# A change to a kernel

A Trainium2 kernel in raw Bass. Each change is traced through the code before it is run; then its result is given, and at the end why.

## The inputs

From the reference program:

~~~python
kernel_name = 'mk_conv_attn_hybrid_d2_conv_nhwc256_76ab5a'
~~~

The reference program's inputs, by name, type and shape:

~~~text
x: float32 [2, 64, 64, 256]
L0_conv_W_lk: float32 [256, 256]
L0_conv_W_rk: float32 [256, 256]
L0_conv_W_lv: float32 [256, 256]
L0_conv_W_rv: float32 [256, 256]
L0_conv_W_out: float32 [256, 256]
L0_conv_ln_agg_g: float32 [256]
L0_conv_ln_agg_b: float32 [256]
L0_conv_W1: float32 [256, 512]
L0_conv_b1: float32 [512]
L0_conv_W2: float32 [512, 256]
L0_conv_b2: float32 [256]
L0_conv_ln2_g: float32 [256]
L0_conv_ln2_b: float32 [256]
L1_attn_Wq: float32 [256, 256]
L1_attn_bq: float32 [256]
L1_attn_Wk: float32 [256, 256]
L1_attn_bk: float32 [256]
L1_attn_Wv: float32 [256, 256]
L1_attn_bv: float32 [256]
L1_ffn_U_i: float32 [256, 256]
L1_ffn_V_i: float32 [256, 256]
L1_ffn_b_i: float32 [256]
L1_ffn_U_f: float32 [256, 256]
L1_ffn_V_f: float32 [256, 256]
L1_ffn_b_f: float32 [256]
L1_ffn_U_c: float32 [256, 256]
L1_ffn_V_c: float32 [256, 256]
L1_ffn_b_c: float32 [256]
L1_ffn_U_o: float32 [256, 256]
L1_ffn_V_o: float32 [256, 256]
L1_ffn_b_o: float32 [256]
~~~

## The kernel

This version passes the check below. Parts that the changes do not touch are left out, as marked.

~~~python
from contextlib import ExitStack
import numpy as np
import concourse.bass as bass
# ... lines 4 to 9 stand in the diff
P = 128
B, N, D = 2, 64, 256
H = 8
DK = D // H
G = 2
HG = H // G
T = N * N
KT = D // P
LN_EPS = 1e-5
class Phase:
    def __init__(self, nc, stack, name):
        self.nc, self.stack, self.name, self.sems = nc, stack, name, []
        stack.callback(self.clear)
    def clear(self):
        with self.nc.Block() as block:
            @block.sync
            def _(sp):
                for sem in self.sems:
                    sp.sem_clear(sem)
    def sb(self, name, shape, dtype=F32):
        return self.stack.enter_context(self.nc.sbuf_tensor(f"{self.name}_{name}", shape, dtype))
    def ps(self, name, shape):
        return self.stack.enter_context(self.nc.psum_tensor(f"{self.name}_{name}", shape, F32))
    def sem(self, name):
# ... lines 34 to 45 stand in the diff
    with ExitStack() as stack:
        ph = Phase(nc, stack, f"sc{b}")
        ident = ph.sb("ident", [P, P])
        wlk = ph.sb("wlk", [P, KT, D])
        wrk = ph.sb("wrk", [P, KT, D])
        lkT = ph.sb("lkT", [P, G, T])
        rkT = ph.sb("rkT", [P, G, T])
        BLK = 512
        NBLK = T // BLK
        with ExitStack() as inner:
# ... lines 56 to 58 left out
            psT = pj.ps("psT", [P, KT, BLK])
            psP = pj.ps("psP", [P, 2 * G, BLK])
            w_in = pj.sem("w_in")
            x_in = [pj.sem(f"x_in{s}") for s in range(2)]
            turned = pj.sem("turned")
# ... lines 64 to 66 left out
            start_at_head(nc, [turned, xT_done, projected, stored])
            with nc.Block() as block:
                @block.sync
                def _(sp):
                    sp.dma_start(ident[:, :], ident_d).then_inc(w_in, 16)
                    sp.dma_start(wlk[:, :, :], k_rows(w_lk)).then_inc(w_in, 16)
                    sp.dma_start(wrk[:, :, :], k_rows(w_rk)).then_inc(w_in, 16)
                    xb = x[b].rearrange("x a d -> (x a) d")
                    with sp.Fori(0, NBLK // 2) as i:
                        for s in range(2):
                            n = i * 2 + s
                            sp.wait_ge(turned, HEAD + n - 1)
                            sp.dma_start(xin[:, s], xb[bass.ds(n * BLK, BLK), :].rearrange("(t p) d -> p t d", p=P)).then_inc(x_in[s], 16)
                @block.tensor
                def _(pe):
                    pe.wait_ge(w_in, 48)
                    with pe.Fori(0, NBLK // 2) as i:
                        for s in range(2):
# ... lines 85 to 87 left out
                            for k in range(KT):
                                for t in range(BLK // P):
                                    mm = pe.transpose(psT[:, k, t * P:(t + 1) * P], xin[:, s, t, k * P:(k + 1) * P], ident[:, :])
                            mm.then_inc(turned, 1)
                            pe.wait_ge(xT_done, HEAD + n + 1)
                            for j in range(2 * G):
                                w, g = (wlk, wrk)[j // G], j % G
                                pe.wait_ge(stored, HEAD + (n - 1) * (2 * G) + j + 1)
                                for k in range(KT):
                                    mm = pe.matmul(psP[:, j, :], w[:, k, g * P:(g + 1) * P], xT[:, s, k, :], start=(k == 0), stop=(k == KT - 1))
                                mm.then_inc(projected, 1)
                @block.scalar
                def _(act):
                    with act.Fori(0, NBLK // 2) as i:
                        for s in range(2):
                            n = i * 2 + s
                            act.wait_ge(turned, HEAD + n + 1)
                            act.wait_ge(projected, HEAD + (n - 1) * (2 * G))
                            nc.scalar.copy(xT[:, s], psT[:, :, :]).then_inc(xT_done, 1)
                @block.vector
                def _(dve):
                    with dve.Fori(0, NBLK // 2) as i:
                        for s in range(2):
                            n = i * 2 + s
                            for j in range(2 * G):
                                dst = (lkT, rkT)[j // G]
                                dve.wait_ge(projected, HEAD + n * (2 * G) + j + 1)
                                nc.vector.tensor_copy(dst[:, j % G, bass.ds(n * BLK, BLK)], psP[:, j, :]).then_inc(stored, 1)
        with ExitStack() as inner:
# ... lines 117 to 134 left out
            shifted = sm.sem("shifted")
# ... lines 136 to 145 left out
            with nc.Block() as block:
                @block.gpsimd
                def _(pool):
                    with pool.Fori(0, NA // 2) as i:
                        for s in range(2):
                            n = i * 2 + s
                            pool.wait_ge(scored, HEAD + n - 1)
                            for g in range(G):
                                nc.gpsimd.tensor_copy(lks[:, s, g], lk_v[:, g, bass.ds(n * AB, AB), :]).then_inc(lk_cut, 1)
                @block.tensor
                def _(pe):
                    with pe.Fori(0, NA // 2) as i:
                        for s in range(2):
# ... lines 159 to 162 left out
                            for a in range(AB):
                                for g in range(G):
                                    for h in range(HG):
                                        r = slice(h * DK, (h + 1) * DK)
                                        mm = pe.matmul(psS[g * N:(g + 1) * N, s, h, a * N:(a + 1) * N], lks[r, s, g, a, :], rks[r, s, g, a, :],
                                                       start=True, stop=True, tile_position=(h * DK, g * N))
                            mm.then_inc(scored, 1)
# ... lines 170 to 221 left out
def mix_phase(nc, b, x, w_lv, w_rv, ident_d, sel_d, mask_d, att, o_d):
    with ExitStack() as stack:
        ph = Phase(nc, stack, f"mx{b}")
        ident = ph.sb("ident", [P, P])
# ... lines 226 to 231 left out
        with ExitStack() as inner:
            rp = Phase(nc, inner, f"rp{b}")
            psT = rp.ps("psT", [P, 2, 512])
            psR = rp.ps("psR", [P, 2, 512])
            w_in = rp.sem("w_in")
            x_in = [rp.sem(f"x_in{s}") for s in range(2)]
            turned = rp.sem("turned")
# ... lines 239 to 256 left out
                    def turn(n, s, i):
                        pe.wait_ge(x_in[s], i * 32 + 32)
                        pe.wait_ge(xT_done, HEAD + n - 1)
                        for k in range(KT):
                            mm = pe.transpose(psT[:, s, k * P:(k + 1) * P], xin[:, s, k * P:(k + 1) * P], ident[:, :])
                        mm.then_inc(turned, 1)
# ... lines 263 to 293 left out
        with ExitStack() as inner:
            mp = Phase(nc, inner, f"mp{b}")
            YB = 8
            NYB = N // YB
            ZS = 4
# ... lines 299 to 303 left out
            Z = mp.sb("Z", [P, ZS, YB, D])
            cut = mp.sb("cut", [P, 2, 4, D])
            oS = mp.sb("oS", [P, 2, D])
            psT = mp.ps("psT", [P, 512])
# ... lines 308 to 313 left out
            zeroed = mp.sem("zeroed")
            psO_clear = mp.sem("psO_clear")
            turned = mp.sem("turned")
# ... lines 317 to 336 left out
                    def load(n, s):
                        sp.wait_ge(turned, HEAD + n - 1)
                        sp.dma_start(xin[:, s, :], x[b, bass.ds(n * 2, 2)].rearrange("x a d -> (x a) d")).then_inc(x_in[s], 16)
                        sp.wait_ge(gathered, HEAD + (n - 1) * NQ)
                        for c in range(2):
                            sp.dma_start(pair[c * N:(c + 1) * N, s, c], att[b, bass.ds(n * 2 + c, 1)].rearrange("o a (h y) -> (o a) h y", y=N)).then_inc(a_in[s], 16)
# ... lines 343 to 356 left out
                    def turn(n, s, r):
                        pe.wait_ge(x_in[s], r * 16 + 16)
                        pe.wait_ge(xT_done, HEAD + n)
                        for k in range(KT):
                            mm = pe.transpose(psT[:, k * P:(k + 1) * P], xin[:, s, k * P:(k + 1) * P], ident[:, :])
                        mm.then_inc(turned, 1)
# ... lines 363 to 388 left out
                    def step(n, s, r, first=False, last=False):
                        for c in range(NQ):
                            if c == 0:
                                pe.wait_ge(a_in[s], r * 32 + 32)
                            mix(n, s, c)
                            if c > 0:
                                gather(n, c - 1)
                            elif not first:
                                gather(n - 1, NQ - 1)
                            if c == 1 and not last:
                                turn(n + 1, 1 - s, r + s)
                            if c == 2 and not last:
                                lv(n + 1, 1 - s)
                        if last:
                            gather(n, NQ - 1)
# ... lines 404 to 436 left out
                    def step(n, s, r, first=False, last=False):
                        cut_heads(n, 0)
                        if not first:
                            keep_o(n - 1, 1 - s, r)
                        cut_heads(n, 1)
                        if not last:
                            keep_xT(n + 1, 1 - s)
                        cut_heads(n, 2)
                        if not last:
                            keep_lv(n + 1, 1 - s)
                        cut_heads(n, 3)
# ... lines 448 to 488 left out
        ph = Phase(nc, stack, "de")
        ident = ph.sb("ident", [P, P])
# ... lines 491 to 498 left out
        hT = ph.sb("hT", [P, 2, KT, P])
# ... lines 500 to 518 left out
        w_in = ph.sem("w_in")
# ... lines 520 to 569 left out
                def turn(dst, src, blocks, done):
                    for k in range(blocks):
                        mm = pe.transpose(dst[:, k * P:(k + 1) * P], src[:, k * P:(k + 1) * P], ident[:, :])
                    mm.then_inc(done, 1)
                def product(dst, lhsT, w, blocks, done):
                    for k in range(blocks):
                        mm = pe.matmul(dst, lhsT[:, k, :], w[:, k, :], start=(k == 0), stop=(k == blocks - 1))
                    mm.then_inc(done, 1)
# ... lines 578 to 701 left out
def attention_phase(nc, b, t_d, xlT_d, wqT, bq, wkT, bk, wvT, bv, ident_d, t2_d):
    NT = T // P
    BLK = 512
    NBLK = T // BLK
    KB = BLK // P
    with ExitStack() as stack:
        ph = Phase(nc, stack, f"at{b}")
        ident = ph.sb("ident", [P, P])
# ... lines 710 to 720 left out
            w_in = pj.sem("w_in")
# ... lines 722 to 778 left out
        with ExitStack() as inner:
# ... lines 780 to 782 left out
            S = ap.sb("S", [P, 2, NBLK, BLK])
# ... lines 784 to 790 left out
            tin = ap.sb("tin", [P, 2, D])
            t2 = ap.sb("t2", [P, 2, D])
            psS = ap.ps("psS", [P, 4, BLK])
            psT = ap.ps("psT", [P, 2, BLK])
# ... lines 795 to 802 left out
            shifted = ap.sem("shifted")
            exped = ap.sem("exped")
            turned = ap.sem("turned")
# ... lines 806 to 820 left out
            with nc.Block() as block:
                @block.sync
                def _(sp):
                    def load(n, s):
                        sp.wait_ge(added, HEAD + n - 1)
                        sp.dma_start(tin[:, s, :], t_d[b, bass.ds(n * P, P), :]).then_inc(t_in[s], 16)
                    def save(n, s):
                        sp.wait_ge(added, HEAD + n + 1)
                        sp.dma_start(t2_d[b, bass.ds(n * P, P), :], t2[:, s, :]).then_inc(t2_out[s], 16)
# ... lines 830 to 847 left out
                def _(pe):
                    def score(n, s, c):
# ... lines 850 to 852 left out
                        for k in range(KT):
                            mm = pe.matmul(psS[:, c % 4, :], qs[:, s, k, :], kT[:, k, c * BLK:(c + 1) * BLK], start=(k == 0), stop=(k == KT - 1))
                        mm.then_inc(scored, 1)
                    def turn(n, s, c):
                        pe.wait_ge(exped, HEAD + n * C + c + 1)
                        pe.wait_ge(pT_kept, HEAD + n * C + c - 1)
                        for t in range(KB):
                            mm = pe.transpose(psT[:, c % 2, t * P:(t + 1) * P], S[:, s, c, t * P:(t + 1) * P], ident[:, :])
                        mm.then_inc(turned, 1)
                    def weigh(n, s, c):
# ... lines 863 to 865 left out
                        for t in range(KB):
                            mm = pe.matmul(psO[:, s, 0:D], pT[:, c % 2, t, :], v[:, c * KB + t, :],
                                           start=(c == 0 and t == 0), stop=(c == C - 1 and t == KB - 1))
                        mm.then_inc(weighed, 1)
                    def body(n, s, r, ahead):
                        for step in range(C + 4):
                            if ahead and step < C:
                                score(n + 1, 1 - s, step)
                            if 3 <= step < C + 3:
                                turn(n, s, step - 3)
                            if 4 <= step:
                                weigh(n, s, step - 4)
# ... lines 878 to 881 left out
                def _(act):
# ... lines 883 to 890 left out
                    def body(n, s, r, ahead):
                        exponent(n, s, 0)
                        for c in range(C):
                            if c + 1 < C:
                                exponent(n, s, c + 1)
                            if ahead:
                                keep(n + 1, 1 - s, c)
# ... lines 898 to 901 left out
                def _(dve):
                    def most(n, s, c):
                        dve.wait_ge(kept, HEAD + n * C + c + 1)
                        nc.vector.tensor_reduce(mx[:, s, c:c + 1], S[:, s, c, :], AX_X, ALU.max).then_inc(maxed, 1)
                    def bias(n, s):
# ... lines 907 to 909 left out
                        nc.vector.tensor_scalar(shift[:, s, :], top[:, s, :], -SCALE, None, ALU.mult).then_inc(shifted, 1)
                    def keep_pT(n, s, c):
                        dve.wait_ge(turned, HEAD + n * C + c + 1)
                        dve.wait_ge(weighed, HEAD + n * C + c - 1)
                        nc.vector.tensor_copy(pT[:, c % 2], psT[:, c % 2, :].rearrange("p (t q) -> p t q", t=KB)).then_inc(pT_kept, 1)
                    def finish(n, s, r):
                        nc.vector.tensor_reduce(den[:, s, :], part[:, s, :], AX_X, ALU.add).then_inc(summed, 1)
# ... lines 917 to 920 left out
                        dve.wait_ge(t_in[s], r * 16 + 16)
                        dve.wait_ge(t2_out[s], HEAD + r * 16)
                        nc.vector.scalar_tensor_tensor(out=t2[:, s, :], in0=psO[:, s, 0:D], scalar=rden[:, s, :], in1=tin[:, s, :],
                                                       op0=ALU.mult, op1=ALU.add).then_inc(added, 1)
                    def body(n, s, r, ahead):
                        for step in range(C + 3):
                            if ahead and step < C:
                                most(n + 1, 1 - s, step)
                                if step == C - 1:
                                    bias(n + 1, 1 - s)
                            if step >= 3:
                                keep_pT(n, s, step - 3)
                        finish(n, s, r)
# ... lines 934 to 937 left out
def gates_phase(nc, t2_d, u, bg, ident_d, xg_d):
    NT = B * T // P
    GW = 3 * D
    with ExitStack() as stack:
        ph = Phase(nc, stack, "ga")
        ident = ph.sb("ident", [P, P])
# ... lines 944 to 946 left out
        tin = ph.sb("tin", [P, 2, D])
        xl = ph.sb("xl", [P, 2, D])
        xT = ph.sb("xT", [P, 2, KT, P])
        xg = ph.sb("xg", [P, 2, GW])
# ... lines 951 to 954 left out
        psT = ph.ps("psT", [P, 2, 512])
        psG = ph.ps("psG", [P, 2, 1024])
        w_in, eps_set, passed = ph.sem("w_in"), ph.sem("eps_set"), ph.sem("passed")
        t_in = [ph.sem(f"t_in{s}") for s in range(2)]
        g_out = [ph.sem(f"g_out{s}") for s in range(2)]
        stated, aggregated, rooted, inverted, normed, turned, xT_kept, made, biased = (
            ph.sem(n) for n in "stated aggregated rooted inverted normed turned xT_kept made biased".split())
        start_at_head(nc, [stated, aggregated, rooted, inverted, normed, turned, xT_kept, made, biased] + g_out)
        loads = [(ident[:, :], ident_d)] + [(w[:, :, j * D:(j + 1) * D], k_rows(u[j])) for j in range(3)] + [
            (bias[:, j * D:(j + 1) * D], bg[j].rearrange("(o n) -> o n", o=1).broadcast_to([P, D])) for j in range(3)]
        def iterations(eng, body):
            for i in range(4):
                body(i, i % 2, i // 2, lambda k, i=i: i - 2 * k >= 0)
            with eng.Fori(2, NT // 2) as r:
                for s in range(2):
                    body(r * 2 + s, s, r, lambda k: True)
            for i in range(NT, NT + 4):
                body(i, i % 2, i // 2, lambda k, i=i: i - 2 * k < NT)
        with nc.Block() as block:
            @block.sync
            def _(sp):
                for dst, src in loads:
                    sp.dma_start(dst, src).then_inc(w_in, 16)
                def body(i, s, r, live):
                    if live(0):
                        sp.wait_ge(normed, HEAD + i - 1)
                        sp.dma_start(tin[:, s, :], t2_d.rearrange("b t d -> (b t) d")[bass.ds(i * P, P), :]).then_inc(t_in[s], 16)
                    if live(2):
                        n = i - 4
                        sp.wait_ge(biased, HEAD + n + 1)
                        sp.dma_start(xg_d.rearrange("b t d -> (b t) d")[bass.ds(n * P, P), :], xg[:, s, :]).then_inc(g_out[s], 16)
                iterations(sp, body)
# ... lines 987 to 989 left out
            def _(pe):
                def body(i, s, r, live):
                    if live(1):
# ... lines 993 to 995 left out
                        for k in range(KT):
                            mm = pe.transpose(psT[:, s, k * P:(k + 1) * P], xl[:, s, k * P:(k + 1) * P], ident[:, :])
                        mm.then_inc(turned, 1)
                    if live(2):
# ... lines 1000 to 1002 left out
                        for lo, hi in ((0, 512), (512, GW)):
                            for k in range(KT):
                                mm = pe.matmul(psG[:, s, lo:hi], xT[:, s, k, :], w[:, k, lo:hi], start=(k == 0), stop=(k == KT - 1))
                        mm.then_inc(made, 1)
                pe.wait_ge(w_in, 16 * len(loads))
                iterations(pe, body)
            @block.scalar
            def _(act):
                def body(i, s, r, live):
                    if live(0):
                        act.wait_ge(aggregated, HEAD + i + 1)
                        nc.scalar.activation(std[:, s, :], mv[:, s, 1:2], ACT.Sqrt, bias=eps[:, :]).then_inc(rooted, 1)
                    if live(1):
                        n = i - 2
                        act.wait_ge(turned, HEAD + n + 1)
                        act.wait_ge(made, HEAD + n - 1)
                        nc.scalar.copy(xT[:, s], psT[:, s, 0:D].rearrange("p (k t) -> p k t", k=KT)).then_inc(xT_kept, 1)
                act.wait_ge(eps_set, 1)
                iterations(act, body)
            @block.vector
            def _(dve):
                def body(i, s, r, live):
                    if live(0):
                        dve.wait_ge(t_in[s], r * 16 + 16)
                        nc.vector.bn_stats(stats[:, s, :], tin[:, s]).then_inc(stated, 1)
                        dve.wait_ge(stated, HEAD + i + 1)
                        dve.sem_inc(passed, 1)
                        nc.vector.bn_aggr(mv[:, s, :], stats[:, s, :]).then_inc(aggregated, 1)
                    if live(2):
                        n = i - 4
                        dve.wait_ge(made, HEAD + n + 1)
                        dve.wait_ge(g_out[s], HEAD + (r - 2) * 16)
                        nc.vector.tensor_tensor(xg[:, s, :], psG[:, s, 0:GW], bias[:, :], ALU.add).then_inc(biased, 1)
                    if live(0):
                        dve.wait_ge(rooted, HEAD + i + 1)
                        nc.vector.reciprocal(rstd[:, s, :], std[:, s, :]).then_inc(inverted, 1)
                        dve.wait_ge(inverted, HEAD + i + 1)
                        dve.wait_ge(turned, HEAD + i - 1)
                        nc.vector.tensor_scalar(xl[:, s, :], tin[:, s, :], mv[:, s, 0:1], rstd[:, s, :], ALU.subtract, ALU.mult).then_inc(normed, 1)
                nc.vector.memset(eps[:, :], LN_EPS).then_inc(eps_set, 1)
# ... lines 1043 to 1281 stand in the diff
    mask = np.zeros((P, H), np.float32)
    for j in range(4):
        for xx in range(2):
            for h in range(H):
                p = 32 * j + 8 * xx + h
                mask[p, h] = 1.0
                for q in range(4):
                    sel[p, q, 8 * q + 2 * j + xx] = 1.0
    return {"ident": ident, "sel": sel, "mask": mask}
# ... lines 1291 to 1293 left out
def build(nc, aps, out, kind):
    att = nc.dram_tensor("att", (B, N, N, H * N), F32, kind=kind).ap()
    o_d = nc.dram_tensor("o", (B, N // 2, 2 * N, D), F32, kind=kind).ap()
    t_d = nc.dram_tensor("t", (B, T, D), F32, kind=kind).ap()
    xlT_d = nc.dram_tensor("xlT", (KT, P, B * T), F32, kind=kind).ap()
    t2_d = nc.dram_tensor("t2", (B, T, D), F32, kind=kind).ap()
    xg_d = nc.dram_tensor("xg", (B, T, 3 * D), F32, kind=kind).ap()
    x, ident = aps["x"], aps["ident"]
    w = {n: aps["L0_conv_" + n] for n in _L0}
    for b in range(B):
        scores_phase(nc, b, x, w["W_lk"], w["W_rk"], ident, att)
    for b in range(B):
        mix_phase(nc, b, x, w["W_lv"], w["W_rv"], ident, aps["sel"], aps["mask"], att, o_d)
    dense_phase(nc, x, o_d, w["W_out"], w["ln_agg_g"], w["ln_agg_b"], w["W1"], w["b1"], w["W2"], w["b2"], w["ln2_g"], w["ln2_b"], ident, t_d, xlT_d)
    for b in range(B):
        attention_phase(nc, b, t_d, xlT_d, aps["WqT"], aps["L1_attn_bq"], aps["WkT"], aps["L1_attn_bk"], aps["WvT"], aps["L1_attn_bv"], ident, t2_d)
    gates_phase(nc, t2_d, [aps["L1_ffn_U_" + g] for g in _GATES], [aps["L1_ffn_b_" + g] for g in _GATES], ident, xg_d)
    recurrent_phase(nc, xg_d, [aps["L1_ffn_V_" + g] for g in _GATES], ident, t2_d, out)
def kernel(**inputs):
# ... lines 1313 to 1315 left out
    from concourse.bass_utils import run_bass_kernel_spmd as _run
    given = {n: _np.ascontiguousarray(inputs[n]) for n in ["x"] + ["L0_conv_" + n for n in _L0] + ["L1_attn_" + n for n in _L1]
             + ["L1_ffn_" + m + "_" + g for m in ("U", "V", "b") for g in _GATES]}
    for n in ("q", "k", "v"):
        given[f"W{n}T"] = _np.ascontiguousarray(inputs[f"L1_attn_W{n}"].T)
    given.update(constants())
    nc = _bacc.Bacc("TRN2", target_bir_lowering=False, num_devices=1)
    arrays, aps = {}, {}
    for name, a in given.items():
# ... lines 1325 to 1330 stand in the diff
~~~

## The check

Each version is built for the chip and then run in the instruction-level simulator with its race detector on. The run must end, and the outputs must be finite and agree with the reference within bounds. A version can fail by a data race, a semaphore race, a deadlock, NaN or inf, wrong values, a read of memory that it has not written, or a refusal by the build. The simulator fills memory that was never written with NaN and refuses most reads of bytes that still belong to an earlier tile.

## Change 1, to the kernel above

~~~diff
--- before.py
+++ after.py
@@ -4,6 +4,7 @@
 from concourse import mybir
 F32 = mybir.dt.float32
 I32 = mybir.dt.int32
+F32R = mybir.dt.float32r
 ALU = mybir.AluOpType
 ACT = mybir.ActivationFunctionType
 AX_X = mybir.AxisListType.X
@@ -34,12 +35,12 @@
         self.sems.append(self.stack.enter_context(self.nc.semaphore(f"{self.name}_{name}")))
         return self.sems[-1]
 HEAD = 32
-def start_at_head(nc, sems):
+def start_at_head(nc, sems, head=HEAD):
     with nc.Block() as block:
         @block.sync
         def _(sp):
             for sem in sems:
-                sp.sem_inc(sem, HEAD)
+                sp.sem_inc(sem, head)
 def k_rows(w):
     return w.rearrange("(k p) n -> p k n", p=P)
 def scores_phase(nc, b, x, w_lk, w_rk, ident_d, att):
@@ -1043,239 +1044,248 @@
                 dve.wait_ge(w_in, 16 * len(loads))
                 iterations(dve, body)
 def recurrent_phase(nc, xg_d, v_d, ident_d, t2_d, out):
-    CHUNKS = P // B
-    L = T // CHUNKS
-    WARM = 48
+    L = T // P
     SAME = 2.0 ** -18
     GW = 3 * D
+    TURNS = (L + 1, L)
     with ExitStack() as stack:
         ph = Phase(nc, stack, "re")
         ident = ph.sb("ident", [P, P])
         w = ph.sb("w", [P, KT, GW])
-        hT = ph.sb("hT", [P, 2, KT, P])
-        h = ph.sb("h", [P, 2, D])
-        c = ph.sb("c", [P, 2, D])
-        hc = ph.sb("hc", [P, 2, D])
-        ig = ph.sb("ig", [P, 2, D])
-        tc = ph.sb("tc", [P, 2, D])
-        z = ph.sb("z", [P, 2, GW])
-        gate = ph.sb("gate", [P, 2, GW])
-        xg = ph.sb("xg", [P, 2, GW])
-        tin = ph.sb("tin", [P, 2, D])
-        os = ph.sb("os", [P, 2, D])
-        start = ph.sb("start", [P, 2, D])
-        shifted = ph.sb("shifted", [P, 2, D])
-        gap = ph.sb("gap", [P, 2 * D])
+        w_hi = ph.sb("w_hi", [P, KT, GW], F32R)
+        w_lo = ph.sb("w_lo", [P, KT, GW], F32R)
+        h_hi = ph.sb("h_hi", [P, B, KT, P], F32R)
+        h_lo = ph.sb("h_lo", [P, B, KT, P], F32R)
+        h = ph.sb("h", [P, B, D])
+        c = ph.sb("c", [P, B, D])
+        hc = ph.sb("hc", [P, B, D])
+        ig = ph.sb("ig", [P, B, D])
+        tc = ph.sb("tc", [P, B, D])
+        z = ph.sb("z", [P, B, GW])
+        gate = ph.sb("gate", [P, B, GW])
+        xg = ph.sb("xg", [P, B, 2, GW])
+        tin = ph.sb("tin", [P, B, 2, D])
+        os = ph.sb("os", [P, B, 2, D])
+        start = ph.sb("start", [P, 2, B, D])
+        moved = ph.sb("moved", [P, 2, B, D])
+        gap = ph.sb("gap", [P, 2 * B * D])
         most = ph.sb("most", [P, 1])
         most1 = ph.sb("most1", [1, 1])
         again = ph.sb("again", [1, 1], I32)
-        psA = ph.ps("psA", [P, 512])
-        psB = ph.ps("psB", [P, 512])
-        psT = ph.ps("psT", [P, 512])
+        number = ph.sb("number", [1, 1], I32)
+        psA = [ph.ps(f"psA{g}", [P, 512]) for g in range(B)]
+        psB = [ph.ps(f"psB{g}", [P, 512]) for g in range(B)]
+        psT = [ph.ps(f"psT{g}", [P, 512]) for g in range(B)]
         psM = ph.ps("psM", [P, 512])
         sem = ph.sem
         w_in = sem("w_in")
-        xg_in = [sem(f"xg_in{s}") for s in range(2)]
-        t_in = [sem(f"t_in{s}") for s in range(2)]
-        outed = [sem(f"outed{s}") for s in range(2)]
+        xg_in = [[sem(f"xg_in{g}{s}") for s in range(2)] for g in range(B)]
+        t_in = [[sem(f"t_in{g}{s}") for s in range(2)] for g in range(B)]
+        outed = [[sem(f"outed{g}{s}") for s in range(2)] for g in range(B)]
         ends_in = sem("ends_in")
-        q = {n: sem(n) for n in ("ig_made o_made turned hT_kept ig_added o_added i_ready g_ready o_ready ig_ready c_ready "
-                                 "tanh_ready h_ready hc_ready os_ready started cleared gapped gap_max gap_turned gap_most judged decided").split()}
+        per_group = ("ig_made o_made turned hi_ready hT_ready ig_added o_added i_ready g_ready o_ready ig_ready c_ready "
+                     "tanh_ready h_ready hc_ready os_ready").split()
+        q = [{n: sem(f"{n}{g}") for n in per_group} for g in range(B)]
+        w_hi_ready, w_lo_ready, zeroed, started, gapped, gap_max, gap_turned, gap_most, judged, decided = (
+            sem(n) for n in "w_hi_ready w_lo_ready zeroed started gapped gap_max gap_turned gap_most judged decided".split())
         seen = {e: sem(f"seen_{e}") for e in ("sp", "pe", "act", "dve", "pool")}
-        start_at_head(nc, list(q.values()) + list(seen.values()) + xg_in + t_in + outed + [ends_in])
-        x_rows = xg_d.rearrange("b (n s) d -> (b n) s d", s=L)
-        t_rows = t2_d.rearrange("b (n s) d -> (b n) s d", s=L)
-        out_rows = out.rearrange("b x y d -> (b x y) d").rearrange("(r s) d -> r s d", s=L)
-        def sweeps(eng, name, sweep):
-            with eng.Fori(0, CHUNKS) as k:
-                eng.wait_ge(q["decided"], HEAD + k + 1)
-                eng.sem_inc(seen[name], 1)
-                more = eng.value_load(again[0:1, 0:1], min_val=0, max_val=1)
-                with eng.If(more > 0):
-                    sweep(k)
-                if name == "dve":
-                    eng.sem_inc(q["decided"], 1)
+        start_at_head(nc, [d["os_ready"] for d in q], HEAD + L)
+        start_at_head(nc, [v for l in t_in + outed for v in l], HEAD + L // 2 * 16)
+        start_at_head(nc, [v for d in q for n, v in d.items() if n != "os_ready"] + [v for l in xg_in for v in l]
+                      + [ends_in, zeroed, started, gapped, gap_max, gap_turned, gap_most, judged, decided])
+        rows = lambda a: a.rearrange("b (n s) d -> b n s d", s=L)
+        x_rows, t_rows, out_rows = rows(xg_d), rows(t2_d), rows(out.rearrange("b x y d -> b (x y) d"))
+        def at(v, step):
+            return v[:, bass.ds(step, 1), :].rearrange("n o d -> n (o d)")
+        def runs(eng, name, run):
+            run(0, False)
+            eng.wait_ge(decided, HEAD + 1)
+            with eng.While(lambda: eng.value_load(again[0:1, 0:1], min_val=0, max_val=1) > 0):
+                k = eng.value_load(number[0:1, 0:1], min_val=1, max_val=P + 1)
+                run(k, True)
+                if name != "dve":
+                    eng.wait_ge(decided, k + 1 + HEAD)
+                    eng.sem_inc(seen[name], 1)
+        def steps(eng, body, first=0):
+            with eng.Fori(first, L // 2) as r:
+                for s in range(2):
+                    body(r * 2 + s, s, r)
         with nc.Block() as block:
             @block.sync
             def _(sp):
-                def load(count, s, step, full, r):
-                    sp.wait_ge(q["o_added"], HEAD + count - 1)
-                    sp.dma_start(xg[:, s, :], x_rows[:, bass.ds(step, 1), :].rearrange("r o d -> r (o d)")).then_inc(xg_in[s], 16)
+                def load(k, g, n, s, full):
+                    sp.wait_ge(q[g]["o_added"], k * L + n - 1 + HEAD)
+                    sp.dma_start(xg[:, g, s, :], at(x_rows[g], n)).then_inc(xg_in[g][s], 16)
                     if full:
-                        sp.wait_ge(q["os_ready"], HEAD + count - WARM - 1)
-                        sp.dma_start(tin[:, s, :], t_rows[:, bass.ds(step, 1), :].rearrange("r o d -> r (o d)")).then_inc(t_in[s], 16)
-                def save(count, s, step):
-                    sp.wait_ge(q["os_ready"], HEAD + count - WARM + 1)
-                    sp.dma_start(out_rows[:, bass.ds(step, 1), :].rearrange("r o d -> r (o d)"), os[:, s, :]).then_inc(outed[s], 16)
-                def move_ends(steps):
-                    sp.wait_ge(q["h_ready"], HEAD + steps)
-                    sp.wait_ge(q["cleared"], HEAD + 1)
-                    last = 1
-                    for j, buf in enumerate((h, c)):
-                        for b in range(B):
-                            lo, hi = b * CHUNKS, (b + 1) * CHUNKS
-                            sp.dma_start(shifted[lo + 1:hi, j, :], buf[lo:hi - 1, last, :]).then_inc(ends_in, 16)
-                def prepare():
-                    sp.dma_start(ident[:, :], ident_d).then_inc(w_in, 16)
-                    for j in range(3):
-                        sp.dma_start(w[:, :, j * D:(j + 1) * D], k_rows(v_d[j])).then_inc(w_in, 16)
-                def warm():
-                    with sp.Fori(0, WARM // 2) as i:
-                        for s in range(2):
-                            load(i * 2 + s, s, i * 2 + s + L - WARM, False, i)
-                    move_ends(WARM)
-                def sweep(k):
-                    base = k * L + WARM
-                    load(base, 0, 0, True, None)
-                    load(base + 1, 1, 1, True, None)
-                    with sp.Fori(0, L // 2 - 1) as i:
-                        for s in range(2):
-                            save(base + i * 2 + s, s, i * 2 + s)
-                            load(base + i * 2 + s + 2, s, i * 2 + s + 2, True, None)
+                        sp.wait_ge(q[g]["os_ready"], k * L + n - 1 + HEAD)
+                        sp.dma_start(tin[:, g, s, :], at(t_rows[g], n)).then_inc(t_in[g][s], 16)
+                def save(k, g, n, s):
+                    sp.wait_ge(q[g]["os_ready"], k * L + n + 1 + HEAD)
+                    sp.dma_start(at(out_rows[g], n), os[:, g, s, :]).then_inc(outed[g][s], 16)
+                def run(k, full):
                     for s in range(2):
-                        save(base + L - 2 + s, s, L - 2 + s)
-                    move_ends(base + L)
-                    for s in range(2):
-                        sp.wait_ge(outed[s], (k * (L // 2) + L // 2) * 16 + HEAD)
-                    sp.sem_inc(seen["sp"], 1)
-                prepare()
-                warm()
-                sweeps(sp, "sp", sweep)
+                        for g in range(B):
+                            load(k, g, s, s, full)
+                    with sp.Fori(0, L // 2 - 1) as r:
+                        for s in range(2):
+                            for g in range(B):
+                                if full:
+                                    save(k, g, r * 2 + s, s)
+                                load(k, g, r * 2 + s + 2, s, full)
+                    if full:
+                        for s in range(2):
+                            for g in range(B):
+                                save(k, g, L - 2 + s, s)
+                    for g in range(B):
+                        sp.wait_ge(q[g]["h_ready"], k * (L + 1) + L + 1 + HEAD)
+                        for j, buf in enumerate((h, c)):
+                            sp.dma_start(moved[1:P, j, g, :], buf[0:P - 1, g, :]).then_inc(ends_in, 16)
+                    if full:
+                        for g in range(B):
+                            for s in range(2):
+                                sp.wait_ge(outed[g][s], (k + 1) * (L // 2) * 16 + HEAD)
+                                sp.sem_inc(seen["sp"], 1)
+                sp.dma_start(ident[:, :], ident_d).then_inc(w_in, 16)
+                for j in range(3):
+                    sp.dma_start(w[:, :, j * D:(j + 1) * D], k_rows(v_d[j])).then_inc(w_in, 16)
+                sp.wait_ge(zeroed, HEAD + 2)
+                runs(sp, "sp", run)
             @block.tensor
             def _(pe):
-                def turn(src):
+                def turn(g):
                     for j in range(KT):
-                        mm = pe.transpose(psT[:, j * P:(j + 1) * P], src[:, j * P:(j + 1) * P], ident[:, :])
-                    mm.then_inc(q["turned"], 1)
-                def step(count, turns, s):
-                    pe.wait_ge(q["hT_kept"], HEAD + turns + 1)
-                    for dst, lo, hi, done in ((psA, 0, 512, "ig_made"), (psB, 512, GW, "o_made")):
-                        for j in range(KT):
-                            mm = pe.matmul(dst[:, 0:hi - lo], hT[:, s, j, :], w[:, j, lo:hi], start=(j == 0), stop=(j == KT - 1))
-                        mm.then_inc(q[done], 1)
-                    pe.wait_ge(q["h_ready"], HEAD + count + 1)
-                    turn(h[:, s])
-                def prepare():
-                    pe.wait_ge(w_in, 64)
-                def warm():
-                    pe.wait_ge(q["started"], HEAD + 1)
-                    turn(start[:, 0])
-                    with pe.Fori(0, WARM // 2) as i:
-                        for s in range(2):
-                            step(i * 2 + s, i * 2 + s, s)
-                def sweep(k):
-                    pe.wait_ge(q["hT_kept"], k * (L + 1) + WARM + 1 + HEAD)
-                    turn(start[:, 0])
-                    with pe.Fori(0, L // 2) as i:
-                        for s in range(2):
-                            step(k * L + WARM + i * 2 + s, k * (L + 1) + WARM + 1 + i * 2 + s, s)
-                    pe.wait_ge(q["gap_max"], HEAD + k + 1)
-                    pe.transpose(psM[0:1, 0:P], most[:, :], ident[:, :]).then_inc(q["gap_turned"], 1)
-                prepare()
-                warm()
-                sweeps(pe, "pe", sweep)
+                        mm = pe.transpose(psT[g][:, j * P:(j + 1) * P], h[:, g, j * P:(j + 1) * P], ident[:, :])
+                    mm.then_inc(q[g]["turned"], 1)
+                def product(g, dst, lo, hi, done):
+                    terms = [(a, b, j) for j in range(KT) for a, b in ((h_hi, w_hi), (h_hi, w_lo), (h_lo, w_hi))]
+                    for i, (a, b, j) in enumerate(terms):
+                        mm = pe.matmul(dst[:, 0:hi - lo], a[:, g, j, :], b[:, j, lo:hi], start=(i == 0), stop=(i == len(terms) - 1))
+                    mm.then_inc(q[g][done], 1)
+                def run(k, full):
+                    def step(n, s, r):
+                        for g in range(B):
+                            o = 1 - g
+                            pe.wait_ge(q[g]["hT_ready"], k * TURNS[g] + n + 1 + HEAD)
+                            product(g, psA[g], 0, 512, "ig_made")
+                            pe.wait_ge(q[o]["h_ready"], k * (L + 1) + n + (1, 2)[g] + HEAD)
+                            turn(o)
+                            product(g, psB[g], 512, GW, "o_made")
+                    pe.wait_ge(q[0]["h_ready"], k * (L + 1) + 1 + HEAD)
+                    turn(0)
+                    steps(pe, step)
+                    if full:
+                        pe.wait_ge(gap_max, HEAD + k)
+                        pe.transpose(psM[0:1, 0:P], most[:, :], ident[:, :]).then_inc(gap_turned, 1)
+                pe.wait_ge(w_in, 64)
+                pe.wait_ge(w_lo_ready, 1)
+                runs(pe, "pe", run)
             @block.scalar
             def _(act):
-                def keep_hT(turns, s):
-                    act.wait_ge(q["turned"], HEAD + turns + 1)
-                    nc.scalar.copy(hT[:, s], psT[:, 0:D].rearrange("p (k t) -> p k t", k=KT)).then_inc(q["hT_kept"], 1)
-                def step(count, turns, s):
-                    act.wait_ge(q["ig_added"], HEAD + count + 1)
-                    nc.scalar.activation(gate[:, s, 0:D], z[:, s, 0:D], ACT.Sigmoid).then_inc(q["i_ready"], 1)
-                    nc.scalar.activation(gate[:, s, D:2 * D], z[:, s, D:2 * D], ACT.Tanh).then_inc(q["g_ready"], 1)
-                    act.wait_ge(q["o_added"], HEAD + count + 1)
-                    nc.scalar.activation(gate[:, s, 2 * D:GW], z[:, s, 2 * D:GW], ACT.Sigmoid).then_inc(q["o_ready"], 1)
-                    act.wait_ge(q["c_ready"], HEAD + count + 1)
-                    nc.scalar.activation(tc[:, s], c[:, s], ACT.Tanh).then_inc(q["tanh_ready"], 1)
-                    keep_hT(turns + 1, 1 - s)
-                def warm():
-                    keep_hT(0, 0)
-                    with act.Fori(0, WARM // 2) as i:
-                        for s in range(2):
-                            step(i * 2 + s, i * 2 + s, s)
-                def sweep(k):
-                    keep_hT(k * (L + 1) + WARM + 1, 0)
-                    with act.Fori(0, L // 2) as i:
-                        for s in range(2):
-                            step(k * L + WARM + i * 2 + s, k * (L + 1) + WARM + 1 + i * 2 + s, s)
-                warm()
-                sweeps(act, "act", sweep)
+                def run(k, full):
+                    def tanh_c(g, n):
+                        act.wait_ge(q[g]["c_ready"], k * (L + 1) + n + 2 + HEAD)
+                        nc.scalar.activation(tc[:, g], c[:, g], ACT.Tanh).then_inc(q[g]["tanh_ready"], 1)
+                    def keep_hi(g, n):
+                        act.wait_ge(q[g]["turned"], k * TURNS[g] + n + 1 + HEAD)
+                        nc.scalar.copy(h_hi[:, g], psT[g][:, 0:D].rearrange("p (k t) -> p k t", k=KT)).then_inc(q[g]["hi_ready"], 1)
+                    def step(n, s, r, first=False):
+                        for g in range(B):
+                            o = 1 - g
+                            if not (first and g == 0):
+                                tanh_c(o, n - 1 + g)
+                            keep_hi(o, n + g)
+                            act.wait_ge(q[g]["ig_added"], k * L + n + 1 + HEAD)
+                            nc.scalar.activation(gate[:, g, 0:D], z[:, g, 0:D], ACT.Sigmoid).then_inc(q[g]["i_ready"], 1)
+                            nc.scalar.activation(gate[:, g, D:2 * D], z[:, g, D:2 * D], ACT.Tanh).then_inc(q[g]["g_ready"], 1)
+                            act.wait_ge(q[g]["o_added"], k * L + n + 1 + HEAD)
+                            nc.scalar.activation(gate[:, g, 2 * D:GW], z[:, g, 2 * D:GW], ACT.Sigmoid).then_inc(q[g]["o_ready"], 1)
+                    keep_hi(0, 0)
+                    step(0, 0, 0, first=True)
+                    step(1, 1, 0)
+                    steps(act, step, 1)
+                    tanh_c(1, L - 1)
+                runs(act, "act", run)
             @block.vector
             def _(dve):
-                def step(count, r, s):
-                    dve.wait_ge(xg_in[s], (r + 1) * 16 + HEAD)
-                    dve.wait_ge(q["ig_made"], HEAD + count + 1)
-                    nc.vector.tensor_tensor(z[:, s, 0:512], psA[:, :], xg[:, s, 0:512], ALU.add).then_inc(q["ig_added"], 1)
-                    dve.wait_ge(q["o_made"], HEAD + count + 1)
-                    nc.vector.tensor_tensor(z[:, s, 512:GW], psB[:, 0:GW - 512], xg[:, s, 512:GW], ALU.add).then_inc(q["o_added"], 1)
-                    dve.wait_ge(q["g_ready"], HEAD + count + 1)
-                    nc.vector.tensor_tensor(ig[:, s], gate[:, s, 0:D], gate[:, s, D:2 * D], ALU.mult).then_inc(q["ig_ready"], 1)
-                    dve.wait_ge(q["hc_ready"], HEAD + count + 1)
-                    dve.wait_ge(q["ig_ready"], HEAD + count + 1)
-                    nc.vector.tensor_tensor(c[:, s], ig[:, s], hc[:, s], ALU.add).then_inc(q["c_ready"], 1)
-                    dve.wait_ge(q["tanh_ready"], HEAD + count + 1)
-                    nc.vector.tensor_tensor(h[:, s], gate[:, s, 2 * D:GW], tc[:, s], ALU.mult).then_inc(q["h_ready"], 1)
-                def prepare():
-                    nc.vector.memset(start[:, :, :], 0.0).then_inc(q["started"], 1)
-                    nc.vector.memset(shifted[:, :, :], 0.0).then_inc(q["cleared"], 1)
-                def warm():
-                    with dve.Fori(0, WARM // 2) as i:
-                        for s in range(2):
-                            step(i * 2 + s, i, s)
-                    dve.wait_ge(ends_in, HEAD + 64)
-                    nc.vector.tensor_copy(start[:, :, :], shifted[:, :, :]).then_inc(q["started"], 1)
-                    dve.wait_ge(q["started"], HEAD + 2)
-                    nc.vector.memset(again[:, :], 1).then_inc(q["decided"], 1)
-                def sweep(k):
-                    with dve.Fori(0, L // 2) as i:
-                        for s in range(2):
-                            step(k * L + WARM + i * 2 + s, k * (L // 2) + i + WARM // 2, s)
-                    dve.wait_ge(ends_in, k * 64 + 128 + HEAD)
-                    nc.vector.tensor_tensor(gap[:, :], shifted[:, :, :].rearrange("p j d -> p (j d)"), start[:, :, :].rearrange("p j d -> p (j d)"),
-                                            ALU.subtract).then_inc(q["gapped"], 1)
-                    dve.wait_ge(q["gapped"], HEAD + k + 1)
-                    nc.vector.tensor_reduce(most[:, :], gap[:, :], AX_X, ALU.max, apply_absolute_value=True).then_inc(q["gap_max"], 1)
-                    nc.vector.tensor_copy(start[:, :, :], shifted[:, :, :]).then_inc(q["started"], 1)
-                    dve.wait_ge(q["gap_turned"], HEAD + k + 1)
-                    nc.vector.tensor_reduce(most1[:, :], psM[0:1, 0:P], AX_X, ALU.max).then_inc(q["gap_most"], 1)
-                    dve.wait_ge(q["gap_most"], HEAD + k + 1)
-                    nc.vector.tensor_scalar(again[:, :], most1[:, :], SAME, None, ALU.is_gt).then_inc(q["judged"], 1)
-                    dve.wait_ge(q["judged"], HEAD + k + 1)
-                    dve.sem_inc(seen["dve"], 1)
-                prepare()
-                warm()
-                sweeps(dve, "dve", sweep)
+                def run(k, full):
+                    def cell(g, n):
+                        dve.wait_ge(q[g]["hc_ready"], k * (L + 1) + n + 1 + HEAD)
+                        dve.wait_ge(q[g]["ig_ready"], k * L + n + 1 + HEAD)
+                        nc.vector.tensor_tensor(c[:, g], ig[:, g], hc[:, g], ALU.add).then_inc(q[g]["c_ready"], 1)
+                        if full:
+                            dve.wait_ge(q[g]["os_ready"], k * L + n + HEAD)
+                        dve.wait_ge(q[g]["tanh_ready"], k * L + n + 1 + HEAD)
+                        nc.vector.tensor_tensor(h[:, g], gate[:, g, 2 * D:GW], tc[:, g], ALU.mult).then_inc(q[g]["h_ready"], 1)
+                    def keep_lo(g, n):
+                        dve.wait_ge(q[g]["hi_ready"], k * TURNS[g] + n + 1 + HEAD)
+                        nc.vector.tensor_tensor(h_lo[:, g], psT[g][:, 0:D].rearrange("p (k t) -> p k t", k=KT), h_hi[:, g],
+                                                ALU.subtract).then_inc(q[g]["hT_ready"], 1)
+                    def step(n, s, r, first=False):
+                        for g in range(B):
+                            o = 1 - g
+                            if not (first and g == 0):
+                                cell(o, n - 1 + g)
+                            dve.wait_ge(xg_in[g][s], (k * (L // 2) + r + 1) * 16 + HEAD)
+                            dve.wait_ge(q[g]["ig_made"], k * L + n + 1 + HEAD)
+                            nc.vector.tensor_tensor(z[:, g, 0:512], psA[g][:, :], xg[:, g, s, 0:512], ALU.add).then_inc(q[g]["ig_added"], 1)
+                            keep_lo(o, n + g)
+                            dve.wait_ge(q[g]["o_made"], k * L + n + 1 + HEAD)
+                            nc.vector.tensor_tensor(z[:, g, 512:GW], psB[g][:, 0:GW - 512], xg[:, g, s, 512:GW], ALU.add).then_inc(q[g]["o_added"], 1)
+                            dve.wait_ge(q[g]["g_ready"], k * L + n + 1 + HEAD)
+                            nc.vector.tensor_tensor(ig[:, g], gate[:, g, 0:D], gate[:, g, D:2 * D], ALU.mult).then_inc(q[g]["ig_ready"], 1)
+                    for g in range(B):
+                        nc.vector.tensor_copy(c[:, g], start[:, 1, g]).then_inc(q[g]["c_ready"], 1)
+                        nc.vector.tensor_copy(h[:, g], start[:, 0, g]).then_inc(q[g]["h_ready"], 1)
+                    keep_lo(0, 0)
+                    step(0, 0, 0, first=True)
+                    step(1, 1, 0)
+                    steps(dve, step, 1)
+                    cell(1, L - 1)
+                    dve.wait_ge(ends_in, k * 64 + 64 + HEAD)
+                    if full:
+                        flat = "p j g d -> p (j g d)"
+                        nc.vector.tensor_tensor(gap[:, :], moved[:, :, :, :].rearrange(flat), start[:, :, :, :].rearrange(flat),
+                                                ALU.subtract).then_inc(gapped, 1)
+                        dve.wait_ge(gapped, HEAD + k)
+                        nc.vector.tensor_reduce(most[:, :], gap[:, :], AX_X, ALU.max, apply_absolute_value=True).then_inc(gap_max, 1)
+                        dve.wait_ge(gap_max, HEAD + k)
+                    nc.vector.tensor_copy(start[:, :, :, :], moved[:, :, :, :]).then_inc(started, 1)
+                    if full:
+                        dve.wait_ge(gap_turned, HEAD + k)
+                        nc.vector.tensor_reduce(most1[:, :], psM[0:1, 0:P], AX_X, ALU.max).then_inc(gap_most, 1)
+                        dve.wait_ge(gap_most, HEAD + k)
+                        nc.vector.tensor_scalar(again[:, :], most1[:, :], SAME, None, ALU.is_gt)
+                    else:
+                        nc.vector.memset(again[:, :], 1)
+                    dve.wait_ge(started, k + 2 + HEAD)
+                    nc.vector.tensor_scalar(number[:, :], number[:, :], 1, None, ALU.add).then_inc(judged, 1)
+                    dve.wait_ge(judged, k + 1 + HEAD)
+                    dve.sem_inc(decided, 1)
+                nc.vector.memset(start[:, :, :, :], 0.0).then_inc(started, 1)
+                nc.vector.memset(number[:, :], 0).then_inc(zeroed, 1)
+                nc.vector.memset(moved[:, :, :, :], 0.0).then_inc(zeroed, 1)
+                dve.wait_ge(w_in, 64)
+                nc.vector.tensor_copy(w_hi[:, :, :], w[:, :, :]).then_inc(w_hi_ready, 1)
+                dve.wait_ge(w_hi_ready, 1)
+                nc.vector.tensor_tensor(w_lo[:, :, :], w[:, :, :], w_hi[:, :, :], ALU.subtract).then_inc(w_lo_ready, 1)
+                runs(dve, "dve", run)
             @block.gpsimd
             def _(pool):
-                def product(hv, cv, s):
-                    nc.gpsimd.tensor_tensor(hc[:, s], hv, cv, ALU.mult).then_inc(q["hc_ready"], 1)
-                def warm():
-                    pool.wait_ge(q["started"], HEAD + 1)
-                    product(start[:, 0], start[:, 1], 0)
-                    with pool.Fori(0, WARM // 2 - 1) as i:
-                        for s in range(2):
-                            pool.wait_ge(q["h_ready"], HEAD + i * 2 + s + 1)
-                            product(h[:, s], c[:, s], 1 - s)
-                    pool.wait_ge(q["h_ready"], HEAD + WARM - 1)
-                    product(h[:, 0], c[:, 0], 1)
-                def sweep(k):
-                    def give(i, s):
-                        pool.wait_ge(t_in[s], (k * (L // 2) + i + 1) * 16 + HEAD)
-                        pool.wait_ge(outed[s], (k * (L // 2) + i) * 16 + HEAD)
-                        nc.gpsimd.tensor_tensor(os[:, s], h[:, s], tin[:, s], ALU.add).then_inc(q["os_ready"], 1)
-                    product(start[:, 0], start[:, 1], 0)
-                    with pool.Fori(0, L // 2 - 1) as i:
-                        for s in range(2):
-                            pool.wait_ge(q["h_ready"], k * L + WARM + i * 2 + s + 1 + HEAD)
-                            product(h[:, s], c[:, s], 1 - s)
-                            give(i, s)
-                    pool.wait_ge(q["h_ready"], k * L + WARM + L - 1 + HEAD)
-                    product(h[:, 0], c[:, 0], 1)
-                    give(L // 2 - 1, 0)
-                    pool.wait_ge(q["h_ready"], k * L + WARM + L + HEAD)
-                    give(L // 2 - 1, 1)
-                warm()
-                sweeps(pool, "pool", sweep)
+                def run(k, full):
+                    def product(g, n):
+                        pool.wait_ge(q[g]["h_ready"], k * (L + 1) + n + 1 + HEAD)
+                        nc.gpsimd.tensor_tensor(hc[:, g], h[:, g], c[:, g], ALU.mult).then_inc(q[g]["hc_ready"], 1)
+                    def step(n, s, r):
+                        for g in range(B):
+                            product(g, n + 1)
+                            if full:
+                                pool.wait_ge(t_in[g][s], (k * (L // 2) + r + 1) * 16 + HEAD)
+                                pool.wait_ge(outed[g][s], (k * (L // 2) + r) * 16 + HEAD)
+                                nc.gpsimd.tensor_tensor(os[:, g, s], h[:, g], tin[:, g, s], ALU.add).then_inc(q[g]["os_ready"], 1)
+                    for g in range(B):
+                        product(g, 0)
+                    steps(pool, step)
+                runs(pool, "pool", run)
 def constants():
     ident = np.eye(P, dtype=np.float32)
     sel = np.zeros((P, 4, 32), np.float32)
@@ -1325,6 +1335,6 @@
         arrays[f"in_{name}"] = a
         aps[name] = nc.dram_tensor(f"in_{name}", a.shape, _mybir.dt.from_np(a.dtype), kind="ExternalInput").ap()
     out = nc.dram_tensor("out_0", (B, N, N, D), _mybir.dt.float32, kind="ExternalOutput").ap()
-    build(nc, aps, out, "Internal")
+    build(nc, aps, out, "ExternalOutput")
     r = _run(nc, [arrays], core_ids=[0])
     return r.results[0]["out_0"]
~~~

### Trace

**Step 1. The hunks in order.**
- Imports: `F32R` is added.
- `start_at_head` gains a `head` argument. Old callers keep 32.
- `recurrent_phase` is rewritten. `L` becomes 4096 // 128 = 32, and each of the 2 batches is a group `g` with 128 chunks on partitions. There are new buffers `w_hi`, `w_lo`, `h_hi`, `h_lo`, `moved` and `number`, and PSUM `psA`, `psB`, `psT` per group plus `psM`. Per-group semaphores are new. The warm sweep becomes `run(0, False)`, then a `While` of `run(k, True)`.
- `kernel`: intermediates become `"ExternalOutput"`.

**Step 2. Space and banks.** Seven PSUM tiles of [P, 512] fp32 take 7 of 8 banks. The SBUF buffers listed come to about 78 KiB per partition, against about 208. Semaphores in the phase: 1 + 12 + 1 + 32 + 10 + 5 = 61. None of these is over a limit.

**Step 3. New operands.** `w_hi` is a Vector copy of `w`, and `w_lo` is `w - w_hi`; `pe.wait_ge(w_lo_ready, 1)` precedes all products. `h_hi` is written by ScalarE from `psT`, and `h_lo` by VectorE with one PSUM input (`psT`) and one SBUF input, so the limit of one PSUM tensor input per Vector instruction holds. The products sum hi·hi + hi·lo + lo·hi with `start` only on the first of 6, over 512 and 256 columns, one bank each. GpSimd touches only SBUF. The Trainium skill does not say how float32r rounds, but the split compensates for rounding on write.

**Step 4. Counts per run.** `h_ready[g]` and `c_ready[g]` rise once for the copy from `start` and 32 times for `cell`: 33, matching `k * (L + 1)`. `hc_ready` rises once for `product(g, 0)` and 32 times for `product(g, n + 1)`: 33. `turned[0]` rises once before the loop and 32 times inside: 33; `turned[1]` 32. That is `TURNS = (L + 1, L)`. `os_ready` starts at 32 + 32, and `t_in` and `outed` at 32 + 256, standing for the absent output of run 0. For k = 1, r = 0 the wait is (16 + 0 + 1)·16 + 32 = 304 = 288 + 16. The counts agree.

**Step 5. Could the four engines wait in a ring?** Run 0, n = 0: VectorE copies c and h for both groups; PE does `turn(0)`; ScalarE does `keep_hi(0, 0)`; VectorE does `keep_lo(0, 0)`; PE makes `psA[0]`, then `turn(1)`, then `psB[0]`. ScalarE skips `tanh_c` and does `keep_hi(1, 0)`, while VectorE adds `psA[0]`, then `keep_lo(1, 0)`. At g = 1, `cell(0, 0)` needs `hc_ready[0]` = 33 (from `product(0, 0)`) and `tanh_c(0, 0)`. PE then turns `h[0]` at `h_ready` 34.
A middle trip, n = 15, g = 0: `cell(1, 14)` comes before `turn(1)`, which wants `h_ready[1]` = 32 + 16. Last, n = 31: `turn(0)` wants 65 = 32 + 33, given by `cell(0, 31)`; `cell(1, 31)` follows the loop. The cycle advances. In full runs `cell(g, n)` wants `os_ready` of step n - 1, which Pool issues before `product(g, n + 1)`.

**Step 6. PSUM reuse.** `psT[0]` is rewritten only after PE waited `hT_ready[0]`, and `keep_lo` itself waited `hi_ready`. `psA[g]` and `psB[g]` are rewritten after `hT_ready[g]` of the next state, whose `keep_lo` is issued after both adds of that group on VectorE's FIFO. At a run boundary the new `h_ready` follows `keep_lo(0, L)` on the same queue. Closed.

**Step 7. `xg`, `tin`, `moved`, `again`, `number`.** `load` of step n waits `o_added` for n - 1 increments, so the slot's step n - 2 is finished. `moved` is zeroed before SP passes `zeroed` = 34, and row 0 stays zero. Four end DMAs give 64 per run, and VectorE waits the full total. `again` and `number` are rewritten after VectorE has used work of every other engine in that run, so their earlier loads are ordered. `again` carries no increment of its own, but `judged` is on the next Vector instruction, and the PSUM page of the Trainium skill calls the queue strict FIFO.

**Step 8. Does everything reading `h` and `c` in run k finish before run k + 1 overwrites them?** The first writes of a run are `nc.vector.tensor_copy(c[:, g], start[:, 1, g])` and `nc.vector.tensor_copy(h[:, g], start[:, 0, g])`, with no wait of their own. The readers of the last state are:
- the end DMAs, covered by `ends_in`;
- `turn(0)`, covered by `hi_ready` in `keep_lo(0, L)`;
- `tanh_c(1, L - 1)`, covered by `tanh_ready`;
- Pool's `product(g, L)`, from `product(g, n + 1)` at n = 31, which is not under `if full`.

The last one reads `h[:, g]` and `c[:, g]` and raises `hc_ready[g]` to 32 + 33 = 65. In run 0 the greatest value VectorE waits for is in `cell(g, 31)`: 31 + 1 + 32 = 64. The wait for 65 does not occur before the copies of run 1; the next `hc_ready` wait is `cell(0, 0)` of run 1, after them.

**Step 9. Does another chain close it?** For k >= 1 yes: Pool issues `os` of step 31 after `product(g, 32)`, SP's last `save` waits `os_ready`, and only then issues the end DMAs on which VectorE waits. In run 0 both the `os` addition and the saves sit under `if full`. SP waits only `h_ready` = 65, which Pool's product also waits for; they are siblings. After `ends_in`, VectorE waits `started`, `judged` and `decided`, all its own. `again` was set to 1 by memset, so run 1 certainly starts. Pool's product(·, 32) of run 0 and VectorE's `c` and `h` copies of run 1 are unordered. The overview page of the Trainium skill says the engines run in parallel and synchronise only through semaphores, and the time taken by the end DMAs is no ordering.

**Step 10. The rest.** `rows` and `at` slice [128, 256] or [128, 768], in agreement with the tiles. The `ExternalOutput` kind leaves `out_0` selected. The gap test against `2.0 ** -18` repeats until ends agree, so values should converge.

**Step 11. Forecast.** One fault was found: a write-after-read on `h` and `c` between Pool at the end of run 0 and VectorE at the start of run 1, present in every execution and unprotected by any semaphore. The DMA latency probably hides it in values, so it should be met as a data race. The remaining doubt is whether the detector judges by ordering or by actual overlap.

Verdict before the run: it fails with a data race (chance of passing: 24 in 100).

### Result

The version failed with a data race.

~~~text
RaceCondition: Single-core race (core 0)
WRITE(re_c) without proper synchronization with prior op READ(re_c) which is Pool instruction #693, but this WRITE is only synchronized with Pool instructions through #692.
Prior Instruction I-12013 :  PL TensorTensor wait:S[re_h_ready0]>=R[Pool_tmp_12010] out=[dt.float32@re_hc_set:[[512, 128], [1, 256]]] in=[dt.float32@re_h_set:[[512, 128], [1, 256]], dt.float32@re_c_set:[[512, 128], [1, 256]]] op=AluOpType.mult  update:S[re_hc_ready0]++1
Current Instruction I-11753 : DVE TensorCopy out=[dt.float32@re_c_set:[[512, 128], [1, 256]]] in=[dt.float32@re_start_set+512:[[1024, 128], [1, 256]]]  update:S[re_c_ready0]++1
~~~

## Trying a fix

Steps 8 and 9 found this. Pool #693 is group 0's run 0 `product(g, L)`, raising `re_hc_ready0` to 65; VectorE had waited only for 64, hence "through #692", before run 1's `re_c` copy. Each group needs the previous run's last `hc_ready` before both copies.

~~~diff
--- before.py
+++ after.py
@@ -1235,4 +1235,5 @@
                             nc.vector.tensor_tensor(ig[:, g], gate[:, g, 0:D], gate[:, g, D:2 * D], ALU.mult).then_inc(q[g]["ig_ready"], 1)
                     for g in range(B):
+                        dve.wait_ge(q[g]["hc_ready"], k * (L + 1) + HEAD)
                         nc.vector.tensor_copy(c[:, g], start[:, 1, g]).then_inc(q[g]["c_ready"], 1)
                         nc.vector.tensor_copy(h[:, g], start[:, 0, g]).then_inc(q[g]["h_ready"], 1)
~~~

For run 1 the wait is 33 + 32 = 65, exactly Pool's last product, so both copies follow it for either group. Run 0 waits for 32, the starting value. No ring forms: `cell(g, 31)` has already given Pool its input. The next increment needs the new `h_ready`, hence comes after the wait. The remaining risk is a fault in runs 1 onward, which the first error kept from being reached. Chance of passing: 77 in 100.

The patched version passed the check.

The run confirms the cure: the check that stopped at the copies now passes, though the patched version was not run on a chip. It gives up only the overlap that was the fault; run 0 asks for the starting 32, and later runs were already ordered. The wait for 64 on `re_hc_ready0` alone reaches only `product(0, 31)`. The product that Pool issues just before #693 is `product(1, 31)`, so "through #692" fits the wait for 64 on `re_hc_ready1`.

## Why change 1 failed

A reused buffer may be overwritten only after its last reader, and an engine's own queue orders no other engine: the overview page says engines synchronise only through semaphores. Before the change, `start` was not copied into `h` and `c`; VectorE's first write to `c` in a sweep followed its wait for that sweep's first product, which Pool issues after all earlier ones. A chip has the same hazard; whether DMA latency hides it there is not run.

The trace in hindsight. Steps 8 and 9 decided it. Step 2 is false in a number: "come to about 78 KiB"; the listed buffers are 76.5 KiB plus a few bytes, still far below the limit. The deciding counts, in steps 4 and 8, hold on recount. Step 8's list of readers is incomplete: `tanh_c(0, L - 1)` also reads the last `c`, ordered by the `tanh_ready` wait in `cell(0, 31)`, and in full runs the last `os` addition reads `h`, ordered by the chain of step 9. On the doubt left in step 11, whether the detector judges by ordering, the only evidence is the wording of its message, which complains of missing synchronisation and says nothing of overlap in time. The pass does not settle it, because the added wait removes both the missing order and any overlap.

To carry over. Where one routine is run both with and without an optional stage, check at the boundary whether the final reads of a reused buffer were ordered only through that stage; here a semaphore count of 65 was reached but 64 was the most anyone waited for before the copies of run 1.
